# Reordering of the first image's projections, first score row, bias fold and base steps between the opening stage and the first attention block

A Trainium2 kernel in raw Bass, reviewed for correctness before it was run.

## The reference

~~~python
import numpy as np
import jax
import jax.numpy as jnp
def _softmax(x, axis=-1):
    return jax.nn.softmax(x, axis=axis)
def _gelu(x):
    return jax.nn.gelu(x, approximate=True)
def _silu(x):
    return jax.nn.silu(x)
def _sigmoid(x):
    return jax.nn.sigmoid(x)
def _layernorm(x, axis=-1, eps=1e-5):
    m = jnp.mean(x, axis=axis, keepdims=True)
    v = jnp.var(x, axis=axis, keepdims=True)
    return (x - m) / jnp.sqrt(v + eps)
def _scatter_add(tgt, idx, src, axis=0):
    return tgt.at[idx].add(src)
def _segment_sum(src, seg, n):
    return jax.ops.segment_sum(src, seg, n)
kernel_name = 'mk_conv_attn_hybrid_d2_conv_nchw128_f0c822'
def setup_inputs(seed: int = 0):
    np.random.seed(seed)
    _w = jnp.asarray
    def _rec_inputs():
        import jax
        import jax.numpy as jnp
        _gk = jax.random.key(seed)
        x = -0.0006537 + 1.001 * jax.random.normal(jax.random.fold_in(_gk, 1), (8, 128, 48, 48), jnp.float32)
        return x
    x = _rec_inputs()
    def _L0_conv_setup():
        import jax, jax.numpy as jnp
        import numpy as np
        B, C, H, W = (8, 128, 48, 48)
        RED = 16
        key = jax.random.key(seed)
        ks = jax.random.split(key, 8)
        s = 0.05
        return {'x': jax.random.normal(ks[0], (B, C, H, W), jnp.float32), 'Wq': jax.random.normal(ks[1], (C, C), jnp.float32) * s, 'bq': jnp.zeros((C,), jnp.float32), 'Wk': jax.random.normal(ks[2], (C, C), jnp.float32) * s, 'bk': jnp.zeros((C,), jnp.float32), 'Wv': jax.random.normal(ks[3], (C, C), jnp.float32) * s, 'bv': jnp.zeros((C,), jnp.float32), 'se_w1': jax.random.normal(ks[4], (C // RED, C), jnp.float32) * s, 'se_w2': jax.random.normal(ks[5], (C, C // RED), jnp.float32) * s, 'gamma': jax.random.normal(ks[6], (1,), jnp.float32)}
    _L0_conv_all = _L0_conv_setup()
    _L0_conv_in = {k: v for k, v in _L0_conv_all.items() if k in ('Wq', 'bq', 'Wk', 'bk', 'Wv', 'bv', 'se_w1', 'se_w2', 'gamma', )}
    del _L0_conv_all
    def _L1_attn_setup():
        import jax, jax.numpy as jnp
        import numpy as np
        key = jax.random.key(seed)
        seq = jax.random.normal(key, (32, 2048, 128), dtype=jnp.float32)
        return {'seq': seq}
    _L1_attn_all = _L1_attn_setup()
    _L1_attn_in = {k: v for k, v in _L1_attn_all.items() if k in ()}
    del _L1_attn_all
    def _L1_ffn_setup():
        import jax, jax.numpy as jnp
        import numpy as np
        B, N, D, C, E, K = (8, 8192, 128, 128, 8, 2)
        key = jax.random.key(seed)
        k0, k1, k2 = jax.random.split(key, 3)
        x = jax.random.normal(k0, (B, N, D), dtype=jnp.float32)
        router_w = jax.random.normal(k1, (D, E), dtype=jnp.float32) * 0.05
        router_b = jnp.zeros((E,), dtype=jnp.float32)
        expert_w = jax.random.normal(k2, (E, D, C), dtype=jnp.float32) * (1.0 / np.sqrt(D))
        expert_b = jnp.zeros((E, C), dtype=jnp.float32)
        return {'x': x, 'router_w': router_w, 'router_b': router_b, 'expert_w': expert_w, 'expert_b': expert_b}
    _L1_ffn_all = _L1_ffn_setup()
    _L1_ffn_in = {k: v for k, v in _L1_ffn_all.items() if k in ('router_w', 'router_b', 'expert_w', 'expert_b', )}
    del _L1_ffn_all
    return {
        "x": x,
        "L0_conv_Wq": _L0_conv_in["Wq"],
        "L0_conv_bq": _L0_conv_in["bq"],
        "L0_conv_Wk": _L0_conv_in["Wk"],
        "L0_conv_bk": _L0_conv_in["bk"],
        "L0_conv_Wv": _L0_conv_in["Wv"],
        "L0_conv_bv": _L0_conv_in["bv"],
        "L0_conv_se_w1": _L0_conv_in["se_w1"],
        "L0_conv_se_w2": _L0_conv_in["se_w2"],
        "L0_conv_gamma": _L0_conv_in["gamma"],
        "L1_ffn_router_w": _L1_ffn_in["router_w"],
        "L1_ffn_router_b": _L1_ffn_in["router_b"],
        "L1_ffn_expert_w": _L1_ffn_in["expert_w"],
        "L1_ffn_expert_b": _L1_ffn_in["expert_b"],
    }
def reference(x, L0_conv_Wq, L0_conv_bq, L0_conv_Wk, L0_conv_bk, L0_conv_Wv, L0_conv_bv, L0_conv_se_w1, L0_conv_se_w2, L0_conv_gamma, L1_ffn_router_w, L1_ffn_router_b, L1_ffn_expert_w, L1_ffn_expert_b):
    import jax
    import jax.numpy as jnp
    def _L0_conv_ref(x, Wq, bq, Wk, bk, Wv, bv, se_w1, se_w2, gamma):
        import jax, jax.numpy as jnp
        import numpy as np
        B, C, H, W = (8, 128, 48, 48)
        RED = 16
        b, c, h, w = x.shape
        n = h * w
        xf = x.reshape(b, c, n)
        q = jnp.einsum('oc,bcn->bon', Wq, xf) + bq[None, :, None]
        k = jnp.einsum('oc,bcn->bon', Wk, xf) + bk[None, :, None]
        v = jnp.einsum('oc,bcn->bon', Wv, xf) + bv[None, :, None]
        energy = jnp.einsum('bci,bcj->bij', q, k)
        attn = jax.nn.softmax(energy, axis=-1)
        out = jnp.einsum('bcj,bij->bci', v, attn).reshape(b, c, h, w)
        y = jnp.mean(x, axis=(2, 3))
        y = jax.nn.relu(y @ se_w1.T)
        y = jax.nn.sigmoid(y @ se_w2.T)
        x_se = x * y[:, :, None, None]
        return gamma[0] * out + x_se
    def _L1_attn_ref(seq):
        import jax, jax.numpy as jnp
        import numpy as np
        attn = jnp.einsum('blc,bmc->blm', seq, seq)
        attn = jax.nn.softmax(attn, axis=2)
        out = jnp.einsum('blm,bmc->blc', attn, seq)
        return out
    def _L1_ffn_ref(x, router_w, router_b, expert_w, expert_b):
        import jax, jax.numpy as jnp
        import numpy as np
        B, N, D, C, E, K = (8, 8192, 128, 128, 8, 2)
        router_probs = jax.nn.softmax(x @ router_w + router_b, axis=-1)
        top_p, top_i = jax.lax.top_k(router_probs, K)
        top_p = top_p / jnp.sum(top_p, axis=-1, keepdims=True)
        expert_out = jnp.einsum('bnd,edc->bnec', x, expert_w) + expert_b
        gathered = jnp.take_along_axis(expert_out, top_i[..., None], axis=2)
        return jnp.einsum('bnk,bnkc->bnc', top_p, gathered)
    def _gn(v, G=32, eps=1e-5):
        B_, C_, H_, W_ = v.shape
        g = v.reshape(B_, G, C_ // G, H_, W_)
        m = jnp.mean(g, axis=(2, 3, 4), keepdims=True)
        s = jnp.var(g, axis=(2, 3, 4), keepdims=True)
        return ((g - m) / jnp.sqrt(s + eps)).reshape(v.shape)
    def _ln_c(v, eps=1e-6):
        m = jnp.mean(v, axis=1, keepdims=True)
        s = jnp.var(v, axis=1, keepdims=True)
        return (v - m) / jnp.sqrt(s + eps)
    def _ln_t(v, eps=1e-5):
        m = jnp.mean(v, axis=-1, keepdims=True)
        s = jnp.var(v, axis=-1, keepdims=True)
        return (v - m) / jnp.sqrt(s + eps)
    def _to_tokens(v):
        B_, C_, H_, W_ = v.shape
        return v.reshape(B_, C_, H_ * W_).transpose(0, 2, 1)
    def _from_tokens(t, like):
        B_, C_, H_, W_ = like.shape
        return t.transpose(0, 2, 1).reshape(B_, C_, H_, W_)
    x = x + _L0_conv_ref(_gn(x), L0_conv_Wq, L0_conv_bq, L0_conv_Wk, L0_conv_bk, L0_conv_Wv, L0_conv_bv, L0_conv_se_w1, L0_conv_se_w2, L0_conv_gamma)
    t = _to_tokens(x)
    t = t + _L1_attn_ref(_ln_t(t))
    t = t + _L1_ffn_ref(_ln_t(t), L1_ffn_router_w, L1_ffn_router_b, L1_ffn_expert_w, L1_ffn_expert_b)
    x = _from_tokens(t, x)
    return x
_drawn_inputs = setup_inputs
def setup_inputs(seed=0):
    import zlib
    import numpy as np
    out = dict(_drawn_inputs(seed))
    spreads = {'L0_conv_bq': (0.0, 0.1),
     'L0_conv_bk': (0.0, 2.0),
     'L0_conv_bv': (0.0, 0.1),
     'L1_ffn_router_b': (0.0, 0.1),
     'L1_ffn_expert_b': (0.0, 0.296)}
    factors = {'L0_conv_se_w1': 21.376, 'L0_conv_se_w2': 8.0}
    for name, (base, spread) in spreads.items():
        noise = np.random.default_rng([zlib.crc32(name.encode()), seed]).standard_normal(out[name].shape)
        drawn = base * np.exp(spread * noise) if base else spread * noise
        out[name] = jnp.asarray(drawn.astype(out[name].dtype))
    for name, factor in factors.items():
        out[name] = (out[name] * factor).astype(out[name].dtype)
    return out
~~~

## The kernel before

This version passed the check below.

Parts that the change does not touch are left out, as marked.

~~~python
import concourse.bass as bass
from concourse import mybir
from contextlib import ExitStack
F32 = mybir.dt.float32
F32R = mybir.dt.float32r
ALU = mybir.AluOpType
ACT = mybir.ActivationFunctionType
AX = mybir.AxisListType
B, C, NTOK = 8, 128, 48 * 48
E, RED = 8, 8
TILE = 128
NT = NTOK // TILE
BW = 3 * TILE
NB = NTOK // BW
TPB = BW // TILE
LW = 2 * BW
LB = NTOK // LW
CHUNK = 512
QC = [(a, min(CHUNK, NTOK - a)) for a in range(0, NTOK, CHUNK)]
EC = [(0, CHUNK), (CHUNK, 3 * CHUNK), (4 * CHUNK, NTOK - 4 * CHUNK)]
GN_EPS, LN_EPS = 1e-5, 1e-5
SHIFT = C / 2.0
LAG = 2
LAG0 = 3
PTS = 6
RING0 = 6
ROW_BUFFER = {(0, 0): 1, (0, 1): 0, (1, 0): 3, (1, 1): 2, (2, 0): 4, (2, 1): 4}
def piece_of(j):
    return next(u for u, (a, w) in enumerate(EC) if a <= j * TILE < a + w)
EARLIER_BLOCK = {1: {9: [("uln",)], 12: [("uapply",)], 15: [("ut",)]},
                 2: {8: [("router",)], 11: [("gates",)]},
                 3: {7: [("expert", 0)], 8: [("scaled", 0)], 12: [("expert", 1)], 13: [("scaled", 1)]},
                 4: {7: [("expert", 2)], 8: [("scaled", 2)], 13: [("yt",)]}}
BASE_TILES = {(1, 9): [0], (2, 9): [1], (3, 9): [2], (3, 12): [3], (4, 9): [4], (4, 12): [5]}
IMAGE = {(5, 1): [("stat", 0)], (5, 4): [("stat", 1)], (5, 7): [("stat", 2)], (5, 10): [("stat", 3)], (5, 13): [("stat", 4)],
         (6, 1): [("stat", 5)], (6, 3): [("gn_mean",)], (6, 5): [("gn_dev",)], (6, 7): [("gn_var",)],
         (6, 9): [("gn_norm",), ("xgnorm", 0)], (6, 11): [("se_in",)], (6, 13): [("xgnorm", 1)], (6, 15): [("se_out",)],
         (6, 17): [("xgnorm", 2)]}
def values(b, n, j):
    of = {0: (n - 2, [NT - 2]), 1: (n - 2, [NT - 1]), 2: (n - 2, []), NT - 1: (n - 1, [j - LAG0, j - LAG0 + 1])}
    m, tiles = of.get(j, (n - 1, [j - LAG0]))
    if m < 0:
        return []
    return [("pv", b, m, t) for t in tiles] + ([("oevac", b, m)] if NT - 1 in tiles else [])
def attention0(b, n, j):
    s = []
    k = j % 6
    row = n * TPB + j // 6
    scores = [("score", b, n, row % TPB, k)] if n < NB and k < len(QC) else []
    if n < NB and k == len(QC) - 1:
        scores.append(("row_max", b, n, row % TPB))
    if j == NT - 2:
        s += scores
    if n >= 1:
        s.append(("pt", b, n - 1, j))
    s += [("baset", b, m) for m in BASE_TILES.get((n, j), [])]
    if n + 1 < NB and j == 13 and (n or not b):
        s.append(("qproj", b, n + 1))
    if n >= 2:
        s += {4: [("ot", b, n - 2)], 13: [("tnt", b, n - 2)]}.get(j, [])
    s += values(b, n, j)
    if j != NT - 2:
        s += scores
    if n < NB and k == len(QC):
        s.append(("exp", b, n, row % TPB, 0))
    if 1 <= k + 1 < len(EC) and (TPB + 1 if b else 1) <= row <= NB * TPB:
        s.append(("exp", b, (row - 1) // TPB, (row - 1) % TPB, k + 1))
    if n in EARLIER_BLOCK and b:
        s += [(kind, b - 1, 4, *more) for kind, *more in EARLIER_BLOCK[n].get(j, [])]
    if b + 1 < B:
        s += [(kind, b + 1, *more) for kind, *more in IMAGE.get((n, j), [])]
    if n >= 2:
        s += {2: [("rowsum", b, n - 2)], 5: [("ln", b, n - 2)], 10: [("lnapply", b, n - 2)],
              15: [("lnhigh", b, n - 2)], 16: [("lnlow", b, n - 2)]}.get(j, [])
    return s
def statistics(b):
    return [("stat", b, m) for m in range(NB)] + [("gn_mean", b), ("gn_dev", b), ("gn_var", b), ("gn_norm", b),
                                                  ("se_in", b), ("se_out", b)]
def moe(b, m, norm, ut, router, experts, out):
    s = {router: [("router", b, m)], router + 1: [("gates", b, m)], out: [("yt", b, m)]}
    if ut is not None:
        merge(s, {ut: [("ut", b, m)]})
    if norm is not None:
        merge(s, {norm: [("uln", b, m)], norm + 1: [("uapply", b, m)]})
    for i, slot in enumerate(experts):
        s.setdefault(slot, []).append((("expert", "scaled")[i % 2], b, m, i // 2))
    return s
MOE_SLOTS = [(5, 9, 11, range(13, 19), 20), (21, 24, 26, range(28, 34), 35), (31, 33, 35, range(37, 43), 44),
             (39, 42, 43, [45, 45, 46, 46, 47, 47], 49), (44, 48, 49, [50, 51, 51, 52, 52, 53], 55)]
O1_SLOTS = [20, 29, 38, 41]
PROJECT_SLOTS = {1: [("xg", 0)], 2: [("xg", 1)], 3: [("kproj", 0)], 4: [("xg", 2)], 5: [("kproj", 1)], 6: [("kproj", 2)],
                 7: [("kproj", 3)], 8: [("kproj", 4)], 9: [("kproj", 5)], 10: [("qproj", 0), ("vproj", 0)], 12: [("vproj", 1)],
                 17: [("base", 0)], 18: [("vproj", 2)], 19: [("vproj", 3), ("qproj", 1)], 20: [("vproj", 4)],
                 22: [("vproj", 5), ("base", 1)], 36: [("base", 2)]}
EARLY_SLOTS = [([13, 14, 15, 16, 17], 18, [19, 21, 22]), ([21, 21, 23, 23, 24], 25, [25, 26, 27]),
               ([25, 26, 27, 29, 30], 31, [32, 34, 36])]
def early(b):
    s = {}
    for r, (banks, top, exps) in enumerate(EARLY_SLOTS):
        for c, slot in enumerate(banks):
            merge(s, {slot: [("score", b, 0, r, c)]})
        merge(s, {top: [("row_max", b, 0, r)]})
        for u, slot in enumerate(exps):
            merge(s, {slot: [("exp", b, 0, r, u)]})
    return s
def merge(slots, more):
    for slot, steps in more.items():
        slots.setdefault(slot, []).extend(steps)
SOON = ("expert", "scaled", "kproj", "vproj", "qproj", "score", "row_max", "gates")
def first_stage():
    s = statistics(0)[:9]
    s += [("xgnorm", 0, 0), ("xg", 0, 0), ("xgnorm", 0, 1), ("kproj", 0, 0), ("xg", 0, 1), ("kproj", 0, 1), ("xgnorm", 0, 2),
          ("kproj", 0, 2), ("xg", 0, 2), ("qproj", 0, 0), ("kproj", 0, 3), ("kproj", 0, 4), ("kproj", 0, 5)]
    rest = {1: [("gn_norm", 0)], 2: [("se_in", 0)], 3: [("se_out", 0)], 5: [("fold", 0, 0)], 7: [("fold", 0, 1), ("base", 0, 0)],
            9: [("fold", 0, 2)], 11: [("foldsplit", 0)], 13: [("base", 0, 1)], 15: [("base", 0, 2)]}
    merge(rest, {slot: [("vproj", 0, m)] for m, slot in enumerate([0, 2, 4, 8, 12, 16])})
    merge(rest, {j: attention0(0, 0, j) for j in range(NT)})
    return s + [step for j in range(NT) for step in rest[j]]
def batch(b):
    s = [step for n in range(2 if b else 1, NB + 1) for j in range(NT) for step in attention0(b, n, j)]
    m, end = NB - 1, LB * NT
    beside = {0: [("pv", b, m, NT - 2), ("pv", b, m, NT - 1), ("oevac", b, m)],
              1: [("rowsum", b, m)],
              2: [("ot", b, m)], 3: [("ln", b, m)], 4: [("lnapply", b, m)], 6: [("lnhigh", b, m)],
              7: [("lnlow", b, m)], 8: [("tnt", b, m)]}
    if b + 1 < B:
        merge(beside, {slot: [(step[0], b + 1, step[1]) for step in steps] for slot, steps in PROJECT_SLOTS.items()})
    for m, slot in enumerate(O1_SLOTS):
        merge(beside, {slot: [("o1t", b, m), ("o1add", b, m)]})
    blocks = [(b - 1, 5)] + [(b, m) for m in range(4)]
    for (c, m), slots in zip(blocks, MOE_SLOTS):
        if c >= 0:
            merge(beside, moe(c, m, *slots))
    if b + 1 < B:
        merge(beside, early(b + 1))
    if b + 1 < B:
        merge(beside, {end + j: attention0(b + 1, 1, j) for j in range(NT)})
        merge(beside, {end + 3: [("o1t", b, 4), ("o1add", b, 4)], end + 5: [("o1t", b, 5), ("o1add", b, 5)]})
    else:
        merge(beside, {end + 2: [("o1t", b, 4), ("o1add", b, 4)], end + 3: [("o1t", b, 5), ("o1add", b, 5)]})
        merge(beside, moe(b, 4, end + 3, end + 5, end + 6, range(end + 8, end + 14), end + 15))
        merge(beside, moe(b, 5, end + 11, end + 13, end + 14, range(end + 16, end + 22), end + 23))
    for w in range(max(beside) + 1):
        if w < end:
            s.append(("s1", b, w))
        steps = beside.get(w, [])
        first = [step for step in steps if step[0] in SOON and w < end - LAG]
        opens = (w - LAG) % NT == 0
        if opens:
            s += first
        if LAG <= w < end + LAG:
            s.append(("pv1", b, w - LAG))
            if (w - LAG) % NT == NT - 1:
                s.append(("o1evac", b, (w - LAG) // NT))
        if not opens:
            s += first
        if w < end:
            s.append(("p1low", b, w))
        s += [step for step in steps if step not in first]
    return s
PLAN = first_stage() + [step for b in range(B) for step in batch(b)]
RAISES = {
    "stat": [], "gn_mean": ["gn_stats_ready"], "gn_dev": ["ring_full", "gn_dev_ready"],
    "gn_var": ["ring_full", "gn_var_ready", "gn_rstd_ready"], "gn_norm": ["se_in_ready"],
    "se_in": ["ring_full", "se_hidden_ready"], "se_out": ["ring_full", "se_exp_ready"],
    "fold": ["ring_full", "bias_left"], "foldsplit": ["bias_folded", "e_hi_ready", "e_split"],
    "xgnorm": ["xg_norm_ready"], "xg": ["xg_hi_ready", "xg_lo_ready"], "base": ["base_done"],
    "kproj": ["ring_full", "k_hi_ready", "k_lo_ready"], "vproj": ["ring_full", "v_hi_ready", "v_lo_ready"],
    "baset": ["ring_full", "base_tok_ready"],
    "qproj": ["ring_full", "q_hi_ready", "q_lo_ready"],
    "score": ["ring_full", "score_ready"], "row_max": ["row_max_ready"], "exp": ["p_rows_ready"],
    "pt": ["ring_full", "pt_hi_ready", "pt_lo_ready"], "pv": ["pv_done"], "oevac": ["o_chan_ready"],
    "rowsum": [], "ot": ["ring_full", "o_added"], "ln": ["ln_var_ready", "ln_rstd_ready"],
# ... lines 174 to 181 left out
LAST = {"score": "score_ready", "s1": "p1_exp_ready", "o1evac": "o1_chan_ready", "fold": "bias_left", "gn_dev": "gn_dev_ready", "gn_var": "gn_var_ready", "se_in": "se_hidden_ready", "se_out": "se_exp_ready",
        "kproj": "k_lo_ready", "vproj": "v_lo_ready", "baset": "base_tok_ready",
        "qproj": "q_lo_ready", "pt": "pt_lo_ready", "ot": "o_added", "tnt": "tnt_lo_ready", "o1t": "o1_added",
        "ut": "u_lo_ready", "router": "logit_max_ready", "expert": "expert_added", "scaled": "terms_ready",
        "yt": "y_chan_ready"}
CHAINED = {"stat": 1, "gn_dev": 2, "se_out": 6, "rowsum": 3, "ot": 2, "ln": 6, "o1add": 5, "uln": 6, "router": 8, "gates": 3,
           "expert": 3, "lnapply": 2, "uapply": 2}
def linked(step):
    return CHAINED.get(step[0], 0)
def count():
    order, links, total = {name: {} for names in RAISES.values() for name in names}, {}, 0
    for step in PLAN:
        for name in RAISES[step[0]]:
            order[name][step] = len(order[name]) + 1
        links[step] = total
        total += linked(step)
    return order, links
ORDER, LINKS = count()
RING = list(ORDER["ring_full"])
def ring_banks():
    free = [RING0, RING0 + 1, 0, 1, 2, 3, 4]
    had, bank, before = {}, {}, {}
    for step in PLAN:
        kind, b = step[0], step[1]
        if (kind, step[-1]) == ("s1", 0):
            free = [i for i in free if i >= RING0]
        taken = {("s1", 0): (0, 1), ("s1", 1): (2, 3), ("pv1", 0): (4,)}.get((kind, step[-1]), ())
        if taken:
            before[step] = [had[i] for i in taken]
        given = {("s1", LB * NT - 1): ((0, 1), ("s1", b, LB * NT - 2)), ("pv1", LB * NT - 2): ((2, 3), ("s1", b, LB * NT - 1)),
                 ("o1evac", LB - 1): ((4,), step)}.get((kind, step[-1]))
        if given:
            free += given[0]
# ... lines 215 to 221 left out
RING_BANK, BANK_BEFORE = ring_banks()
def build(nc, x, wqkv, channel, se, ew, eb, y):
    ctx = ExitStack()
    with ctx:
        def sb(name, shape, dt=F32):
            return ctx.enter_context(nc.sbuf_tensor(name, shape, dt))
        ps = ctx.enter_context(nc.psum_tensor("ps", [128, 8, 512], F32))
# ... lines 229 to 268 left out
        p_rows = row_space[:, 0:5 * NTOK].rearrange("p (s w) -> p s w", s=5)
        terms = p_rows[:, 2, LW:LW + 2 * 5 * 128].rearrange("p (s a w) -> p s a w", s=2, a=5)
        ones = t_late[:, 0, :]
        p1_f = p_rows[:, 0, 0:2 * LW].rearrange("p (s w) -> p s w", s=2)
        o1_chan = [p_rows[:, 2, 0:LW], p_rows[:, 0, 2 * LW:3 * LW]]
        xg_f = p_rows[:, ROW_BUFFER[0, 0], :].rearrange("p (s w) -> p s w", s=LB)
        p1_hi = pt_hi[:, :, :].rearrange("p (s a) w -> p s (a w)", a=2)
        p1_lo = pt_lo[:, :, :].rearrange("p (s a) w -> p s (a w)", a=2)
        w_stage = p_rows[:, 0, 0:384].rearrange("p (a w) -> p a w", a=3)
        FOLD = E * 128 + E
# ... lines 279 to 281 left out
        wait_carrier = sb("wait_carrier", [128, 1])
        gn_raw = sb("gn_raw", [128, NB, 6])
        gn_mv = sb("gn_mv", [128, 2])
        gs = sb("gs", [128, 12])
        gmean, gdev, gsq, gve, grstd, se_in = [gs[:, i:i + 1] for i in range(6)]
        se_h, se_e, ysig, yscale, yshift, se_tmp = [gs[:, i:i + 1] for i in range(6, 12)]
        mx = sb("mx", [128, 2, len(QC)])
# ... lines 289 to 309 left out
        def signal(name):
            return ctx.enter_context(nc.semaphore(name))
# ... lines 312 to 384 left out
        FOLD_PARTS = [(0, 512), (512, 1024), (1024, FOLD)]
# ... lines 386 to 413 left out
        def _(sp):
# ... lines 415 to 428 left out
            for b in range(B):
                if b + 1 < B:
                    sp.wait_ge(ring_full, filled(("baset", b, NB - 1)))
                    if b:
                        sp.wait_ge(tile_added, at(tile_added, "scaled", b - 1, 4, TPB - 1))
# ... lines 434 to 443 left out
            for stored in y_stored:
                sp.wait_ge(stored, 16 * B * (NB // 2))
        @block.gpsimd
        def _(pool):
# ... lines 448 to 493 left out
        def _(act):
# ... lines 495 to 498 left out
            def take(step):
# ... lines 500 to 503 left out
                elif kind == "xg":
                    u = step[2]
                    act.wait_ge(xg_norm_ready, at(xg_norm_ready, "xgnorm", b, u))
                    if u == 0 and b:
                        act.wait_ge(ring_full, filled(("qproj", b - 1, NB - 1)))
                    act.activation(xg_hi[:, u * LW:(u + 1) * LW], xg_f[:, u, :], ACT.Copy)\
                        .then_inc(xg_hi_ready, 1)
                elif kind == "base":
                    u = step[2]
                    act.wait_ge(xg_norm_ready, at(xg_norm_ready, "xgnorm", b, LB - 1))
                    cols = slice(u * LW, (u + 1) * LW)
                    act.activation(x_chan[:, cols], x_chan[:, cols], ACT.Identity, bias=yshift, scale=yscale)\
# ... lines 516 to 521 left out
                elif kind == "vproj":
                    m = step[2]
                    act.wait_ge(ring_full, filled(step))
                    if m == 0 and b:
                        act.wait_ge(pv_done, at(pv_done, "pv", b - 1, NB - 1, NT - 1))
                    act.activation(v_hi[:, TPB * m:TPB * (m + 1), :], tiled(ring_bank(step)[:, 0:BW]), ACT.Copy)\
                        .then_inc(v_hi_ready, 1)
# ... lines 529 to 532 left out
                elif kind == "baset":
# ... lines 534 to 537 left out
                    if m == 0 and b:
                        act.wait_ge(expert_added, at(expert_added, "expert", b - 1, 3, TPB - 1))
                        act.wait_ge(o1_added, at(o1_added, "o1add", b - 1, NB - 1))
                    act.activation(t_tok[:, TPB * m:TPB * (m + 1), :], tiled(ring_bank(step)[:, 0:BW]), ACT.Copy)\
                        .then_inc(base_tok_ready, 1)
# ... lines 543 to 547 left out
                elif kind == "exp":
                    n, r, u = step[2:]
                    act.wait_ge(row_max_ready, at(row_max_ready, "row_max", b, n, r))
                    part = row_part(n, r, *EC[u])
                    act.activation(part, part, ACT.Exp, bias=negmax[:, r:r + 1],
                                   accum_out=dparts[:, n, r, u:u + 1]).then_inc(p_rows_ready, 1)
                elif kind == "pt":
# ... lines 555 to 560 left out
                    elif b:
                        act.wait_ge(pv1_done, at(pv1_done, "pv1", b - 1, LB * NT - 3 + j // 2))
                    act.activation(pt_hi[:, slot, :], ring_bank(step)[:, 0:BW], ACT.Copy)\
                        .then_inc(pt_hi_ready, 1)
                elif kind == "oevac":
# ... lines 566 to 569 left out
                    elif b:
                        act.wait_ge(y_stored[0], 16 * ((b - 1) * (NB // 2) + 2))
                    act.activation(o_chan[:, :], ps[:, 5, 0:BW], ACT.Copy).then_inc(o_chan_ready, 1)
                elif kind == "lnhigh":
                    m = step[2]
                    act.wait_ge(tn_tok_ready, at(tn_tok_ready, "lnapply", b, m))
                    if m == 0 and b:
                        act.wait_ge(pv1_done, at(pv1_done, "pv1", b - 1, LB * NT - 1))
                    act.activation(tn_hi[:, TPB * m:TPB * (m + 1), :], tn_tok[:, :, :], ACT.Identity,
                                   bias=plus_one[:, :])\
# ... lines 580 to 585 left out
                elif kind == "s1":
# ... lines 587 to 589 left out
                    if w == 0:
                        act.wait_ge(ring_full, filled(("pt", b, NB - 1, NT - 1)))
                    if w >= 2:
                        act.wait_ge(p1_lo_ready, at(p1_lo_ready, "p1low", b, w - 2))
# ... lines 594 to 598 left out
                    else:
                        act.wait_ge(pv_done, at(pv_done, "pv", b, NB - 1, NT - PTS + 2 * w + 1))
                    act.wait_ge(p1_exp_ready, at(p1_exp_ready, *step))
                    act.activation(p1_hi[:, w % 3, :], p1_f[:, w % 2, :], ACT.Copy).then_inc(p1_hi_ready, 1)
# ... lines 603 to 628 left out
                elif kind == "yt":
                    mb = step[2]
                    act.wait_ge(ring_full, filled(step))
                    if b or mb >= 2:
                        act.wait_ge(y_stored[out_buffer(mb)], 16 * (b * (NB // 2) + mb // 2))
                    if mb == 5 and b + 1 < B:
                        act.wait_ge(ring_full, filled(("ot", b + 1, NB - 1)))
                    act.activation(y_out[:, out_buffer(mb), :], ring_bank(step)[:, 0:BW], ACT.Identity,
                                   bias=minus_one[:, :])\
# ... lines 638 to 641 left out
        def _(dve):
            dve.wait_ge(consts_made, 12)
            def take(step):
# ... lines 645 to 654 left out
                elif kind == "gn_mean":
                    dve.wait_ge(vector_chain, chained(step, 0))
                    dve.memset(wait_carrier[:, :], 0.0)
                    dve.bn_aggr(gn_mv[:, :], gn_raw[:, :, :]).then_inc(gn_stats_ready, 1)
                    if not b:
                        dve.wait_ge(w_hi_ready, 1)
                        dve.tensor_tensor(w_lo[:, :, :], w_stage, w_hi[:, :, :], ALU.subtract).then_inc(w_lo_ready, 1)
                        dve.wait_ge(biases_loaded, 16)
                        dve.tensor_tensor(biases[:, 4:5], biases[:, 2:3], biases[:, 3:4], ALU.mult).then_inc(w_lo_ready, 1)
                elif kind == "fold":
                    a, z = FOLD_PARTS[step[2]]
                    dve.wait_ge(ring_full, filled(step))
                    dve.tensor_tensor(fold_b[:, a:z], fold_b[:, a:z], ring_bank(step)[:, 0:z - a], ALU.subtract)\
                        .then_inc(bias_left, 1)
                elif kind == "foldsplit":
                    dve.wait_ge(bias_left, len(FOLD_PARTS))
                    dve.scalar_tensor_tensor(out=fold_w, in0=fold_b, scalar=1.0 / C, in1=fold_w, op0=ALU.mult,
                                             op1=ALU.add).then_inc(bias_folded, 1)
# ... lines 673 to 684 left out
                elif kind == "gn_var":
                    dve.wait_ge(ring_full, filled(step))
                    dve.tensor_scalar(gve, ring_bank(step)[:, 0:1], GN_EPS, None, ALU.add)\
                        .then_inc(gn_var_ready, 1)
                elif kind == "gn_norm":
                    dve.wait_ge(gn_rstd_ready, at(gn_rstd_ready, "gn_var", b))
                    dve.tensor_tensor(se_in, gdev, grstd, ALU.mult).then_inc(se_in_ready, 1)
                elif kind == "se_in":
                    dve.wait_ge(ring_full, filled(step))
                    dve.tensor_scalar(se_h[0:RED, :], ring_bank(step)[0:RED, 0:1], 0.0, None, ALU.max)\
                        .then_inc(se_hidden_ready, 1)
                elif kind == "se_out":
                    dve.wait_ge(se_exp_ready, at(se_exp_ready, *step))
                    if not b:
                        dve.wait_ge(w_lo_ready, 2)
                    link(dve.tensor_scalar(se_tmp, se_e, 1.0, None, ALU.add))
# ... lines 701 to 710 left out
                    dve.wait_ge(vector_chain, chained(step, links[0]))
                elif kind == "xgnorm":
                    u = step[2]
                    if u == 0:
                        dve.wait_ge(gn_rstd_ready, at(gn_rstd_ready, "gn_var", b))
                    if u == 0 and b:
                        dve.wait_ge(ring_full, filled(("pt", b - 1, NB - 2, NT - 1)))
                    dve.tensor_scalar(xg_f[:, u, :], x_chan[:, u * LW:(u + 1) * LW], gmean, grstd,
                                      ALU.subtract, ALU.mult).then_inc(xg_norm_ready, 1)
                elif kind == "xg":
                    u = step[2]
                    dve.wait_ge(xg_norm_ready, at(xg_norm_ready, "xgnorm", b, u))
                    dve.wait_ge(xg_hi_ready, at(xg_hi_ready, *step))
                    if u == 0 and b:
                        dve.wait_ge(ring_full, filled(("qproj", b - 1, NB - 1)))
                    dve.tensor_tensor(xg_lo[:, u * LW:(u + 1) * LW], xg_f[:, u, :],
                                      xg_hi[:, u * LW:(u + 1) * LW], ALU.subtract).then_inc(xg_lo_ready, 1)
                elif kind == "kproj":
                    m = step[2]
                    dve.wait_ge(k_hi_ready, at(k_hi_ready, *step))
                    dve.scalar_tensor_tensor(out=k_lo[:, m * BW:(m + 1) * BW], in0=ring_bank(step)[:, 0:BW],
                                             scalar=biases[:, 1:2], in1=k_hi[:, m * BW:(m + 1) * BW], op0=ALU.add,
                                             op1=ALU.subtract).then_inc(k_lo_ready, 1)
                elif kind == "qproj":
                    n = step[2]
                    dve.wait_ge(q_hi_ready, at(q_hi_ready, *step))
                    dve.scalar_tensor_tensor(out=q_lo[:, n % 2, :], in0=ring_bank(step)[:, 0:BW],
                                             scalar=biases[:, 0:1], in1=q_hi[:, n % 2, :], op0=ALU.add,
                                             op1=ALU.subtract).then_inc(q_lo_ready, 1)
                elif kind == "vproj":
                    m = step[2]
                    dve.wait_ge(v_hi_ready, at(v_hi_ready, *step))
                    dve.tensor_tensor(v_lo[:, TPB * m:TPB * (m + 1), :], tiled(ring_bank(step)[:, 0:BW]),
                                      v_hi[:, TPB * m:TPB * (m + 1), :], ALU.subtract).then_inc(v_lo_ready, 1)
                elif kind == "score":
                    n, r, c = step[2:]
                    a, w = QC[c]
                    dve.wait_ge(ring_full, filled(step))
                    if n == 0 and r == 0 and c == 0:
                        dve.wait_ge(xg_hi_ready, at(xg_hi_ready, "xg", b, LB - 1))
                        dve.wait_ge(xg_lo_ready, at(xg_lo_ready, "xg", b, LB - 1))
                    if n == 1 and r == 0 and c == 0 and b:
                        dve.wait_ge(p1_hi_ready, at(p1_hi_ready, "s1", b - 1, LB * NT - 1))
                        dve.wait_ge(p1_lo_ready, at(p1_lo_ready, "p1low", b - 1, LB * NT - 1))
                    if n == 1 and r == 1 and c == 0 and b:
                        dve.wait_ge(tile_added, at(tile_added, "scaled", b - 1, 3, TPB - 1))
                    row = n * TPB + r
                    if row >= 2 and c == 0:
                        dve.wait_ge(row_max_ready, at(row_max_ready, "row_max", b, (row - 2) // TPB, (row - 2) % TPB))
                    dve.tensor_scalar(row_part(n, r, a, w), ring_bank(step)[:, 0:w], 1.0, None, ALU.mult, ALU.max,
                                      accum_out=mx[:, row % 2, c:c + 1]).then_inc(score_ready, 1)
                elif kind == "row_max":
                    n, r = step[2:]
                    dve.wait_ge(score_ready, at(score_ready, "score", b, n, r, len(QC) - 1))
                    if n:
                        dve.wait_ge(p_rows_ready, at(p_rows_ready, "exp", b, n - 1, r, len(EC) - 1))
                    elif b:
                        dve.wait_ge(p_rows_ready, at(p_rows_ready, "exp", b - 1, NB - 1, r, len(EC) - 1))
                    dve.tensor_reduce(negmax[:, r:r + 1], mx[:, (n * TPB + r) % 2, :], AX.X, ALU.max, negate=True)\
                        .then_inc(row_max_ready, 1)
                elif kind == "pt":
                    n, j = step[2:]
                    slot = (n * NT + j) % PTS
                    dve.wait_ge(pt_hi_ready, at(pt_hi_ready, *step))
                    dve.tensor_tensor(pt_lo[:, slot, :], ring_bank(step)[:, 0:BW], pt_hi[:, slot, :],
                                      ALU.subtract).then_inc(pt_lo_ready, 1)
                elif kind == "rowsum":
                    m = step[2]
                    dve.wait_ge(p_rows_ready, at(p_rows_ready, "exp", b, m, TPB - 1, len(EC) - 1))
                    link(dve.tensor_reduce(rg[:, 0, :], dparts[:, m, :, :], AX.X, ALU.add))
                    dve.wait_ge(vector_chain, chained(step, links[0]))
# ... lines 782 to 937 left out
        def _(pe):
# ... lines 939 to 943 left out
            def wait_ring(step):
                for earlier in BANK_BEFORE[step]:
                    kind, *rest = earlier
                    pe.wait_ge(signals[LAST[kind]], at(signals[LAST[kind]], {"o1t": "o1add"}.get(kind, kind), *rest))
            def transpose3(step, src):
                wait_ring(step)
# ... lines 950 to 955 left out
            def take(step):
# ... lines 957 to 962 left out
                elif kind == "gn_var":
                    wait_ring(step)
                    pe.wait_ge(gn_dev_ready, at(gn_dev_ready, "gn_dev", b))
                    pe.matmul(ring_bank(step)[:, 0:1], group[:, :], gsq, start=True, stop=True)\
                        .then_inc(ring_full, 1)
                elif kind == "fold":
                    a, z = FOLD_PARTS[step[2]]
                    pe.wait_ge(fold_loaded, 32)
                    wait_ring(step)
                    pe.matmul(ring_bank(step)[:, 0:z - a], ones[:, :], fold_w[:, a:z], start=True, stop=True)\
                        .then_inc(ring_full, 1)
                elif kind == "se_in":
                    wait_ring(step)
                    if not b:
                        pe.wait_ge(se_loaded, 16)
                    pe.wait_ge(se_in_ready, at(se_in_ready, "gn_norm", b))
                    pe.matmul(ring_bank(step)[0:RED, 0:1], w1_sb[:, :], se_in, start=True, stop=True)\
                        .then_inc(ring_full, 1)
                elif kind == "se_out":
                    wait_ring(step)
                    pe.wait_ge(se_hidden_ready, at(se_hidden_ready, "se_in", b))
                    pe.matmul(ring_bank(step)[:, 0:1], w2_sb[:, :], se_h[0:RED, :], start=True, stop=True)\
                        .then_inc(ring_full, 1)
                elif kind == "qproj":
                    m = step[2]
                    pe.wait_ge(xg_lo_ready, at(xg_lo_ready, "xg", b, m // 2))
                    wait_ring(step)
                    project(ring_bank(step)[:, 0:BW], m, 0).then_inc(ring_full, 1)
                elif kind == "kproj":
                    m = step[2]
                    pe.wait_ge(xg_lo_ready, at(xg_lo_ready, "xg", b, m // 2))
                    if not b and not m:
                        pe.wait_ge(w_lo_ready, 1)
                    wait_ring(step)
                    project(ring_bank(step)[:, 0:BW], m, 1).then_inc(ring_full, 1)
                elif kind == "vproj":
                    m = step[2]
                    pe.wait_ge(xg_lo_ready, at(xg_lo_ready, "xg", b, m // 2))
                    wait_ring(step)
                    for k in range(TPB):
                        tile = slice((TPB * m + k) * 128, (TPB * m + k + 1) * 128)
                        ins = three(ring_bank(step)[:, k * 128:(k + 1) * 128], xg_hi[:, tile], xg_lo[:, tile],
                                    w_hi[:, 2, :], w_lo[:, 2, :])
                    ins.then_inc(ring_full, 1)
                elif kind == "baset":
                    m = step[2]
                    pe.wait_ge(base_done, at(base_done, "base", b, m // 2))
                    transpose3(step, lambda k: x_chan[:, m * BW + k * 128:m * BW + (k + 1) * 128])
                elif kind == "score":
                    n, r, c = step[2:]
                    if c == 0 and r == 0:
                        pe.wait_ge(q_lo_ready, at(q_lo_ready, "qproj", b, n))
                        if n == 0:
                            pe.wait_ge(k_lo_ready, at(k_lo_ready, "kproj", b, NB - 1))
                    wait_ring(step)
                    a, w = QC[c]
                    tile = slice(r * 128, (r + 1) * 128)
                    three(ring_bank(step)[:, 0:w], q_hi[:, n % 2, tile], q_lo[:, n % 2, tile], k_hi[:, a:a + w],
                          k_lo[:, a:a + w]).then_inc(ring_full, 1)
                elif kind == "pt":
                    n, j = step[2:]
                    pe.wait_ge(p_rows_ready, at(p_rows_ready, "exp", b, n, TPB - 1, piece_of(j)))
                    transpose3(step, lambda k: row_part(n, k, j * 128, 128))
                elif kind == "pv":
                    n, j = step[2:]
                    slot = (n * NT + j) % PTS
                    pe.wait_ge(pt_lo_ready, at(pt_lo_ready, "pt", b, n, j))
                    if j == 0:
                        if n:
                            pe.wait_ge(o_chan_ready, at(o_chan_ready, "oevac", b, n - 1))
                        else:
                            pe.wait_ge(v_lo_ready, at(v_lo_ready, "vproj", b, NB - 1))
                            if b:
                                pe.wait_ge(o1_chan_ready, at(o1_chan_ready, "o1evac", b - 1, LB - 1))
                    three(ps[:, 5, 0:BW], v_hi[:, j, :], v_lo[:, j, :], pt_hi[:, slot, :], pt_lo[:, slot, :],
                          start=j == 0, stop=j == NT - 1).then_inc(pv_done, 1)
                elif kind == "ot":
                    pe.wait_ge(o_chan_ready, at(o_chan_ready, "oevac", b, step[2]))
                    transpose3(step, lambda k: o_chan[:, k * 128:(k + 1) * 128])
                elif kind == "tnt":
                    pe.wait_ge(tn_tok_ready, at(tn_tok_ready, "lnapply", b, step[2]))
                    transpose3(step, lambda k: tn_tok[:, k, :])
                elif kind == "s1":
                    w = step[2]
                    ib, j = divmod(w, NT)
                    if ib == 0:
# ... lines 1049 to 1054 left out
                    for i in range(2):
                        cols = slice(ib * LW + i * BW, ib * LW + (i + 1) * BW)
                        ins = three(ps[:, 2 * (w % 2) + i, 0:BW], xt_hi[:, tile], xt_lo[:, tile], xt_hi[:, cols],
                                    xt_lo[:, cols])
                    ins.then_inc(s1_done, 1)
                elif kind == "pv1":
# ... lines 1061 to 1065 left out
                    if j == 0:
                        if ib:
                            pe.wait_ge(o1_chan_ready, at(o1_chan_ready, "o1evac", b, ib - 1))
                        else:
                            pe.wait_ge(o_chan_ready, at(o_chan_ready, "oevac", b, NB - 1))
                            wait_ring(step)
                    for i in range(2):
# ... lines 1073 to 1083 left out
                elif kind == "router":
                    m = step[2]
                    if not b and not m:
                        pe.wait_ge(e_split, 2)
                    pe.wait_ge(u_lo_ready, at(u_lo_ready, "ut", b, m))
# ... lines 1089 to 1109 left out
_INS = ["x", "wqkv", "channel", "se", "ew", "eb"]
def kernel(x, L0_conv_Wq, L0_conv_bq, L0_conv_Wk, L0_conv_bk, L0_conv_Wv, L0_conv_bv, L0_conv_se_w1, L0_conv_se_w2,
# ... lines 1112 to 1132 left out
    for name in _INS:
        arrays[name] = np.ascontiguousarray(laid[name])
        args.append(nc.dram_tensor(name, arrays[name].shape, F32, kind="ExternalInput").ap())
    out = nc.dram_tensor("y", (B, C, NTOK), F32, kind="ExternalOutput").ap()
# ... lines 1137 to 1140 left out
~~~

## The change

The opening of image 0 is shortened. The first row of scores starts as soon as the K columns and normalised parts it needs exist, instead of after the whole K projection. V projections 1 to 5, the expert-bias fold and the base steps leave the opening stage and are spread over block 1 through `FIRST_BLOCK`, where each V projection comes just ahead of the PV tiles that use it. The waits of the first score row become per chunk to match.

~~~diff
--- before.py
+++ after.py
@@ -57,8 +57,10 @@
     if n + 1 < NB and j == 13 and (n or not b):
         s.append(("qproj", b, n + 1))
     if n >= 2:
         s += {4: [("ot", b, n - 2)], 13: [("tnt", b, n - 2)]}.get(j, [])
+    if n == 1 and not b:
+        s += [(kind, 0, *more) for kind, *more in FIRST_BLOCK.get(j, [])]
     s += values(b, n, j)
     if j != NT - 2:
         s += scores
     if n < NB and k == len(QC):
@@ -106,17 +108,18 @@
 def merge(slots, more):
     for slot, steps in more.items():
         slots.setdefault(slot, []).extend(steps)
 SOON = ("expert", "scaled", "kproj", "vproj", "qproj", "score", "row_max", "gates")
+FIRST_BLOCK = {0: [("fold", 0)], 1: [("fold", 1)], 2: [("fold", 2)], 3: [("vproj", 1)], 4: [("foldsplit",)], 5: [("base", 0)],
+               6: [("vproj", 2)], 7: [("base", 1)], 9: [("vproj", 3), ("base", 2)], 12: [("vproj", 4)], 15: [("vproj", 5)]}
 def first_stage():
     s = statistics(0)[:9]
-    s += [("xgnorm", 0, 0), ("xg", 0, 0), ("xgnorm", 0, 1), ("kproj", 0, 0), ("xg", 0, 1), ("kproj", 0, 1), ("xgnorm", 0, 2),
-          ("kproj", 0, 2), ("xg", 0, 2), ("qproj", 0, 0), ("kproj", 0, 3), ("kproj", 0, 4), ("kproj", 0, 5)]
-    rest = {1: [("gn_norm", 0)], 2: [("se_in", 0)], 3: [("se_out", 0)], 5: [("fold", 0, 0)], 7: [("fold", 0, 1), ("base", 0, 0)],
-            9: [("fold", 0, 2)], 11: [("foldsplit", 0)], 13: [("base", 0, 1)], 15: [("base", 0, 2)]}
-    merge(rest, {slot: [("vproj", 0, m)] for m, slot in enumerate([0, 2, 4, 8, 12, 16])})
-    merge(rest, {j: attention0(0, 0, j) for j in range(NT)})
-    return s + [step for j in range(NT) for step in rest[j]]
+    s += [("xgnorm", 0, 0), ("xg", 0, 0), ("xgnorm", 0, 1), ("kproj", 0, 0), ("xg", 0, 1), ("qproj", 0, 0), ("kproj", 0, 1),
+          ("xgnorm", 0, 2), ("score", 0, 0, 0, 0), ("xg", 0, 2), ("kproj", 0, 2), ("score", 0, 0, 0, 1), ("kproj", 0, 3),
+          ("score", 0, 0, 0, 2), ("kproj", 0, 4), ("kproj", 0, 5), ("score", 0, 0, 0, 3), ("score", 0, 0, 0, 4),
+          ("row_max", 0, 0, 0), ("exp", 0, 0, 0, 0)]
+    rest = {8: [("gn_norm", 0)], 10: [("se_in", 0)], 11: [("vproj", 0, 0)], 12: [("se_out", 0)]}
+    return s + [step for j in range(len(QC) + 1, NT) for step in attention0(0, 0, j) + rest.get(j, [])]
 def batch(b):
     s = [step for n in range(2 if b else 1, NB + 1) for j in range(NT) for step in attention0(b, n, j)]
     m, end = NB - 1, LB * NT
     beside = {0: [("pv", b, m, NT - 2), ("pv", b, m, NT - 1), ("oevac", b, m)],
@@ -745,11 +748,11 @@
                 elif kind == "score":
                     n, r, c = step[2:]
                     a, w = QC[c]
                     dve.wait_ge(ring_full, filled(step))
-                    if n == 0 and r == 0 and c == 0:
-                        dve.wait_ge(xg_hi_ready, at(xg_hi_ready, "xg", b, LB - 1))
-                        dve.wait_ge(xg_lo_ready, at(xg_lo_ready, "xg", b, LB - 1))
+                    if n == 0 and r == 0:
+                        dve.wait_ge(xg_hi_ready, at(xg_hi_ready, "xg", b, (a + w - 1) // LW))
+                        dve.wait_ge(xg_lo_ready, at(xg_lo_ready, "xg", b, (a + w - 1) // LW))
                     if n == 1 and r == 0 and c == 0 and b:
                         dve.wait_ge(p1_hi_ready, at(p1_hi_ready, "s1", b - 1, LB * NT - 1))
                         dve.wait_ge(p1_lo_ready, at(p1_lo_ready, "p1low", b - 1, LB * NT - 1))
                     if n == 1 and r == 1 and c == 0 and b:
@@ -1011,12 +1014,12 @@
                 elif kind == "score":
                     n, r, c = step[2:]
                     if c == 0 and r == 0:
                         pe.wait_ge(q_lo_ready, at(q_lo_ready, "qproj", b, n))
-                        if n == 0:
-                            pe.wait_ge(k_lo_ready, at(k_lo_ready, "kproj", b, NB - 1))
+                    a, w = QC[c]
+                    if n == 0 and r == 0:
+                        pe.wait_ge(k_lo_ready, at(k_lo_ready, "kproj", b, (a + w - 1) // BW))
                     wait_ring(step)
-                    a, w = QC[c]
                     tile = slice(r * 128, (r + 1) * 128)
                     three(ring_bank(step)[:, 0:w], q_hi[:, n % 2, tile], q_lo[:, n % 2, tile], k_hi[:, a:a + w],
                           k_lo[:, a:a + w]).then_inc(ring_full, 1)
                 elif kind == "pt":
~~~

## The check

The check is the build for the chip, then a run in the instruction-level simulator with its race detector on. The run must end, and the outputs must be finite and agree with the reference within bounds. The ways it can end:

A. it passes
B. a data race: two accesses to the same memory (SBUF, PSUM or DRAM) that nothing orders, a PSUM bank conflict among them
C. a semaphore race: a wait that different increments can meet, or an increment or clear that is not ordered with a wait and can change what the wait sees
D. deadlock or hang: instructions wait on each other for ever, whether the build finds the cycle, the simulator stops, or the run times out
E. NaN or inf turns up in an output or on the way
F. wrong values: finite, but they differ from the reference by more than the check allows
G. a read of memory that was never written or still holds another tile's data, or an access out of bounds
H. the build refuses the kernel: no space, an operand or instruction that the hardware rules do not allow, or a check of the builder such as low-precision accumulation
I. the chip stops the program with an error

## The review, before the run

The sizes are `NTOK = 2304`, `BW = 384`, `NB = 6`, `TPB = 3`, `NT = 18` and `LW = 768`. The engines' take functions appear to walk `PLAN` in order. The Trainium skill, "Trainium Architecture — The Big Picture", says each engine has its own instruction stream and meets the others only through semaphores. A wait for something that the same stream produces later therefore never ends.

**First score row on PE.** The wait is now for kproj `(a + w - 1) // BW`, which gives 1, 2, 3, 5, 5 for the five chunks. The plan puts kproj 1, 2, 3 and 5 ahead of the matching scores. qproj 0 comes before score 0. Safe.

**First score row on DVE.** The row writes `ROW_BUFFER[0, 0]`, which is also `xg_f`. The waits for xg `(a + w - 1) // LW` are 0, 1, 1, 2, 2. Chunk 1 (columns 512 to 1023) spans parts 0 and 1 and waits for part 1, whose in-order counts imply part 0. xg 2 precedes scores 3 and 4 in the plan. For later images all xg steps precede `early`. Safe.

**Steps dropped with `range(len(QC) + 1, NT)`.** For n = 0, slots 0 to 5 of `attention0` held only the five scores, `row_max` and `exp` piece 0 of row 0. All of them are now listed by hand. Safe.

**base against se_out.** `base` shows no direct wait on the se_out chain. se_out is now at slot 12 of block 0, and its DVE branch ends in a wait on `vector_chain`. ACT's exp of row 2 waits for a `row_max` after that, and base 0 comes in block 1, slot 5. baset 0 at (1, 9) follows base 0. Safe.

**Fold.** The storage of `fold_w` and `fold_b` is in omitted lines. Slots 0 to 4 of block 1 would suit row buffer 2, first written by score row 1 at slot 6. After foldsplit, DVE waits on its own `score_ready` in `row_max`, which separates the two. Another placement (buffer 0 or 4) would make a race, but nothing shown points to one.

**V projections against PV.** This place deserves the least trust. The plan now has vproj 0 at block 0, slot 11, and vproj 1 to 5 at block 1, slots 3, 6, 9, 12 and 15. For n = 1, `values(0, 1, 3)` yields `(n - 1, [j - LAG0])`, so `("pv", 0, 0, 0)` stands in block 1, slot 3, right after vproj 1. Tile t follows at slot t + 3, up to tile 14. That placement suits a wait per group of three tiles.

The PE branch for pv is not touched by the change. At `j == 0` with `n == 0` it still runs `pe.wait_ge(v_lo_ready, at(v_lo_ready, "vproj", b, NB - 1))`. That is vproj 5 of image 0, the sixth increment of `v_lo_ready`. DVE raises this semaphore once per vproj, after `v_hi_ready`, which ACT raises after `ring_full` from PE's own vproj matmul.

When PE reaches pv(0, 0, 0) it has issued vproj 0 and 1 only, so `v_lo_ready` can reach 2 and the wait asks for 6. The matmuls of vproj 2 to 5 stand behind that wait in PE's stream, at slots 6, 9, 12 and 15. PE stops. DVE and ACT then stop at their next `ring_full` wait, for instance for the score of slot 3 or pt of slot 4. No other engine can do those matmuls or raise the count.

Before the change the six vproj steps sat at slots 0, 2, 4, 8, 12 and 16 of block 0, all ahead of this pv, so the same wait could be met. Later images still have every vproj in `PROJECT_SLOTS` by slot 22, before their block 1.

**What could come first.** Ring banks and `BANK_BEFORE` are recomputed from the new plan, and the opening stage shows no unordered access. No build rule is newly touched.

Chances: A 2%, B 4%, C 1%, D 90%, E 0.5%, F 1%, G 0.5%, H 0.5%, I 0.5%.

Forecast: D

## The result

The version deadlocked.

~~~text
DeadlockException: Deadlock detected!
simulate(): machine quiescent with 42 timeline(s) still parked — deadlock:
  core 0 I-10078: parked on SemWait { wait: SyncWait { sync_type: semaphore, id: 101, ant_name: Some("ring_full"), wait_mode: sem_ge_imm, wait_value: Some(40), wait_reg: None }, receive_overhead_ns: 7 }
  core 0 I-10080: parked on DeviceAcquire { device: Engine { engine: DVE, component: WAIT_STAGE }, role: OTHER, parts: DeviceParts { mask: 65535, mode: 0 } }
  core 0 I-10082: parked on DeviceAcquire { device: Engine { engine: DVE, component: WAIT_STAGE }, role: OTHER, parts: DeviceParts { mask: 65535, mode: 0 } }
  core 0 I-10084: parked on DeviceAcquire { device: Engine { engine: DVE, component: WAIT_STAGE }, role: OTHER, parts: DeviceParts { mask: 65535, mode: 0 } }
  core 0 I-10085: parked on DeviceAcquire { device: Engine { engine: DVE, component: WAIT_STAGE }, role: OTHER, parts: DeviceParts { mask: 65535, mode: 0 } }
  core 0 I-10087: parked on DeviceAcquire { device: Engine { engine: DVE, component: WAIT_STAGE }, role: OTHER, parts: DeviceParts { mask: 65535, mode: 0 } }
  core 0 I-10089: parked on DeviceAcquire { device: Engine { engine: DVE, component: WAIT_STAGE }, role: OTHER, parts: DeviceParts { mask: 65535, mode: 0 } }
  core 0 I-1776: parked on SemWait { wait: SyncWait { sync_type: semaphore, id: 101, ant_name: Some("ring_full"), wait_mode: sem_ge_imm, wait_value: Some(41), wait_reg: None }, receive_overhead_ns: 8 }
  core 0 I-1778: parked on DeviceAcquire { device: Engine { engine: Activation, component: WAIT_STAGE }, role: OTHER, parts: DeviceParts { mask: 65535, mode: 0 } }
  core 0 I-1779: parked on DeviceAcquire { device: Engine { engine: Activation, component: WAIT_STAGE }, role: OTHER, parts: DeviceParts { mask: 65535, mode: 0 } }
  core 0 I-1781: parked on DeviceAcquire { device: Engine { engine: Activation, component: WAIT_STAGE }, role: OTHER, parts: DeviceParts { mask: 65535, mode: 0 } }
  core 0 I-1783: parked on DeviceAcquire { device: Engine { engine: Activation, component: WAIT_STAGE }, role: OTHER, parts: DeviceParts { mask: 65535, mode: 0 } }
  core 0 I-1785: parked on DeviceAcquire { device: Engine { engine: Activation, component: WAIT_STAGE }, role: OTHER, parts: DeviceParts { mask: 65535, mode: 0 } }
  core 0 I-1787: parked on DeviceAcquire { device: Engine { engine: Activation, component: WAIT_STAGE }, role: OTHER, parts: DeviceParts { mask: 65535, mode: 0 } }
  core 0 I-20826: parked on DeviceAcquire { device: Engine { engine: PE, component: WAIT_STAGE }, role: OTHER, parts: DeviceParts { mask: 65535, mode: 0 } }
[cut]
~~~

## The repair

A later version passed the same check. Against the failing version:

~~~diff
--- before.py
+++ after.py
@@ -1027,22 +1027,22 @@
                     pe.wait_ge(p_rows_ready, at(p_rows_ready, "exp", b, n, TPB - 1, piece_of(j)))
                     transpose3(step, lambda k: row_part(n, k, j * 128, 128))
                 elif kind == "pv":
                     n, j = step[2:]
                     slot = (n * NT + j) % PTS
                     pe.wait_ge(pt_lo_ready, at(pt_lo_ready, "pt", b, n, j))
                     if j == 0:
                         if n:
                             pe.wait_ge(o_chan_ready, at(o_chan_ready, "oevac", b, n - 1))
-                        else:
-                            pe.wait_ge(v_lo_ready, at(v_lo_ready, "vproj", b, NB - 1))
-                            if b:
-                                pe.wait_ge(o1_chan_ready, at(o1_chan_ready, "o1evac", b - 1, LB - 1))
+                        elif b:
+                            pe.wait_ge(o1_chan_ready, at(o1_chan_ready, "o1evac", b - 1, LB - 1))
+                    if n == 0 and j % TPB == 0:
+                        pe.wait_ge(v_lo_ready, at(v_lo_ready, "vproj", b, j // TPB))
                     three(ps[:, 5, 0:BW], v_hi[:, j, :], v_lo[:, j, :], pt_hi[:, slot, :], pt_lo[:, slot, :],
                           start=j == 0, stop=j == NT - 1).then_inc(pv_done, 1)
                 elif kind == "ot":
                     pe.wait_ge(o_chan_ready, at(o_chan_ready, "oevac", b, step[2]))
                     transpose3(step, lambda k: o_chan[:, k * 128:(k + 1) * 128])
                 elif kind == "tnt":
                     pe.wait_ge(tn_tok_ready, at(tn_tok_ready, "lnapply", b, step[2]))
                     transpose3(step, lambda k: tn_tok[:, k, :])
                 elif kind == "s1":
~~~

## Why

The fault lies between a plan that moved and a wait that did not. `FIRST_BLOCK` puts `("vproj", 1)` at slot 3 of image 0's block 1, and `("vproj", 2)` to `("vproj", 5)` at slots 6, 9, 12 and 15. In that block `values(0, 1, 3)` yields `("pv", 0, 0, 0)` at slot 3, and `attention0` adds the `FIRST_BLOCK` steps before it. On that step PE still ran the unchanged line `pe.wait_ge(v_lo_ready, at(v_lo_ready, "vproj", b, NB - 1))`, which for image 0 asks for the sixth increment.

In PE's order the steps are vproj 0 (block 0, slot 11), vproj 1 (block 1, slot 3), then the waiter pv(0, 0, 0) (slot 3). The matmuls of vproj 2 to 5 come only after it. DVE raises `v_lo_ready` for a vproj after ACT's `v_hi_ready`, and ACT acts only after PE's `ring_full`. So the count stops at 2 while PE waits for 6, and the increments it needs depend on matmuls behind that wait in its own stream.

The semaphore values in the message fit this. Counting `ring_full` once per ring step in plan order:

- The opening list gives 14: gn_dev, gn_var, six kproj, one qproj and five scores.
- The rest of block 0 gives 14 more: ten scores, se_in, vproj 0, se_out and qproj 1. That makes 28.
- Block 1, slots 0 to 2, each give pt, fold and score. That makes 37.
- Slot 3 gives pt (38) and vproj 1 (39). Then comes pv, which raises no `ring_full`.
- Next are score(0, 1, 0, 3), number 40, and pt(0, 0, 4), number 41.

The tool shows one instruction waiting for `ring_full` 40, with others parked at the DVE wait stage. It shows another waiting for 41, with others parked at the Activation wait stage. These are DVE's and ACT's next ring waits once PE stops between 39 and 40. The `DeviceAcquire` lines are instructions that cannot enter an occupied wait stage.

Before the change all six vproj steps stood in block 0, ahead of pv(0, 0, 0). The same wait was then merely stronger than needed, and it could be met.

The cure is the pair `if n == 0 and j % TPB == 0:` and `pe.wait_ge(v_lo_ready, at(v_lo_ready, "vproj", b, j // TPB))`, together with removing the old wait. PV tile j reads `v_hi[:, j, :]` and `v_lo[:, j, :]`, and vproj m writes tiles `TPB * m` to `TPB * (m + 1) - 1`, so `j // TPB` names exactly the producer. For image 0:

| PV tile | Slot in block 1 | Needs vproj | Slot of that vproj |
|---|---|---|---|
| 0 | 3 | 0 | block 0, 11 |
| 3 | 6 | 1 | 3 |
| 6 | 9 | 2 | 6 |
| 9 | 12 | 3 | 9 |
| 12 | 15 | 4 | 12 |
| 15 | 17 | 5 | 15 |

Every producer stands earlier in PE's stream. The other two tiles of each group follow in PE's order. `v_lo` also covers `v_hi`, because DVE waits for `v_hi_ready` first. The data dependency is kept, so this is a cure and not a silenced check; the repaired version passed.

Turning `else:` with a nested `if b:` into `elif b:` only keeps the `o1_chan_ready` wait for later images. Image 0 never took it. The new first-row waits, the hand-written scores, the fold steps and the base steps were left as they were, and the later version passed with them, so they are not the fault.

The PE line naming `v_lo_ready` is not in the printed part of the message, which is cut. That PE stopped at this wait follows from the count, the code order and the repair. The once-per-step count also takes the omitted body of `transpose3` and PE's omitted `gn_dev` branch to raise `ring_full` once each.

## On a chip

It would hang a chip as well: nothing but PE can issue the missing vproj matmuls, and in PE's own stream they stand behind the wait that is never met. "Debugging Trainium Hangs" in the Trainium skill gives an unsatisfiable set of semaphore waits as a cause of hangs, and the order comes from the code; no chip run is shown.

## The review in hindsight

The review named the fault and chose the right letter. The step that decided it was setting the new slots against a wait outside the diff: "The PE branch for pv is not touched by the change." It then gave the wait a number: "`v_lo_ready` can reach 2 and the wait asks for 6."

It also foresaw where the other engines would stop, "for instance for the score of slot 3 or pt of slot 4". Those are ring fills 40 and 41, the two values in the message. The review did not count them; doing so would have tied the forecast to exact values before the run, but the argument did not need it.

Its judgements that the first score row, the dropped slots, base and fold were not at fault agree with the result, since the repaired version passed with that code unchanged. No real flaw shows.

## What to carry to other kernels

When producer steps are moved later so that they interleave with their consumers, search every wait on the producer's semaphore, above all in lines the change does not touch. Write each wait as a count and compare it with how many producers stand earlier in the waiting engine's own stream. A wait for the last of a group, harmless while the whole group ran first, blocks for ever once the waiting engine must itself issue the rest of the group behind that wait. Check that each consumer's wait, its own or one earlier in its stream, covers every producer whose output it reads and asks for none whose work stands behind the wait.
